# Start-up rework: the initial-state gate product is computed from unscaled weights in a spare part of a PSUM bank and added on the vector engine, with bias preparation moved to GpSimd

A Trainium2 kernel in raw Bass, reviewed for correctness before it was run.

## The reference

~~~python
import numpy as np
import jax
import jax.numpy as jnp
def _softmax(x, axis=-1):
    return jax.nn.softmax(x, axis=axis)
def _gelu(x):
    return jax.nn.gelu(x, approximate=True)
def _silu(x):
    return jax.nn.silu(x)
def _sigmoid(x):
    return jax.nn.sigmoid(x)
def _layernorm(x, axis=-1, eps=1e-05):
    m = jnp.mean(x, axis=axis, keepdims=True)
    v = jnp.var(x, axis=axis, keepdims=True)
    return (x - m) / jnp.sqrt(v + eps)
def _scatter_add(tgt, idx, src, axis=0):
    return tgt.at[idx].add(src)
def _segment_sum(src, seg, n):
    return jax.ops.segment_sum(src, seg, n)
kernel_name = 'mk_cond_resid_d2_seqx_r4_9b525d'
def setup_inputs(seed: int=0):
    np.random.seed(seed)
    _w = jnp.asarray
    def _rec_inputs():
        import jax
        import jax.numpy as jnp
        _rk = jax.random.key(seed)
        x = -0.000125 + 0.9999 * jax.random.normal(jax.random.fold_in(_rk, 1), (8, 256, 256), jnp.float32)
        _lenS = 256 - jax.random.randint(jax.random.fold_in(_rk, 7), (8,), 0, max(1, 256 // 4) + 1, jnp.int32)
        _lenS2 = 256 - jax.random.randint(jax.random.fold_in(_rk, 8), (8,), 0, max(1, 256 // 4) + 1, jnp.int32)
        cond_1024 = -0.00493535 + 1.00056 * jax.random.normal(jax.random.fold_in(_rk, 11), (8, 256), jnp.float32)
        return (x, cond_1024)
    x, cond_1024 = _rec_inputs()
    def _L0_cond_setup():
        import jax, jax.numpy as jnp
        import numpy as np
        def _lstm(x, h0, Wx, Wh, b):
            H = h0.shape[1]
            xW = jnp.einsum('ntd,dk->ntk', x, Wx) + b
            c0 = jnp.zeros_like(h0)
            def step(carry, xw_t):
                prev_h, prev_c = carry
                a = xw_t + prev_h @ Wh
                i = jax.nn.sigmoid(a[:, :H])
                f = jax.nn.sigmoid(a[:, H:2 * H])
                o = jax.nn.sigmoid(a[:, 2 * H:3 * H])
                g = jnp.tanh(a[:, 3 * H:])
                next_c = f * prev_c + i * g
                next_h = o * jnp.tanh(next_c)
                return ((next_h, next_c), next_h)
            _, hs = jax.lax.scan(step, (h0, c0), jnp.swapaxes(xW, 0, 1))
            return jnp.swapaxes(hs, 0, 1)
        key = jax.random.key(seed)
        k_x, k_h0, k_wx, k_wh = jax.random.split(key, 4)
        N, T, D, H = (64, 128, 256, 256)
        x = jax.random.normal(k_x, (N, T, D), dtype=jnp.float32)
        h0 = jax.random.normal(k_h0, (N, H), dtype=jnp.float32)
        Wx = jax.random.normal(k_wx, (D, 4 * H), dtype=jnp.float32) / jnp.sqrt(jnp.float32(D))
        Wh = jax.random.normal(k_wh, (H, 4 * H), dtype=jnp.float32) / jnp.sqrt(jnp.float32(H))
        b = jnp.zeros((4 * H,), dtype=jnp.float32)
        return {'x': x, 'h0': h0, 'Wx': Wx, 'Wh': Wh, 'b': b}
    _L0_cond_all = _L0_cond_setup()
    _L0_cond_in = {k: v for k, v in _L0_cond_all.items() if k in ('Wx', 'Wh', 'b')}
    del _L0_cond_all
    def _L1_cond_setup():
        import jax, jax.numpy as jnp
        import numpy as np
        IN_FEATURES = 256
        OUT_FEATURES = 256
        BATCH = 32
        SEQ = 256
        EPS = 1e-08
        key = jax.random.key(seed)
        k1, k2, k3 = jax.random.split(key, 3)
        Efou = jax.random.normal(k1, (BATCH, SEQ, IN_FEATURES), dtype=jnp.float32)
        y = jax.random.normal(k2, (BATCH, IN_FEATURES), dtype=jnp.float32)
        weight = jax.random.normal(k3, (IN_FEATURES, OUT_FEATURES), dtype=jnp.float32)
        return {'Efou': Efou, 'y': y, 'weight': weight}
    _L1_cond_all = _L1_cond_setup()
    _L1_cond_in = {k: v for k, v in _L1_cond_all.items() if k in ('weight',)}
    del _L1_cond_all
    return {'x': x, 'cond_1024': cond_1024, 'L0_cond_Wx': _L0_cond_in['Wx'], 'L0_cond_Wh': _L0_cond_in['Wh'], 'L0_cond_b': _L0_cond_in['b'], 'L1_cond_weight': _L1_cond_in['weight']}
def reference(x, cond_1024, L0_cond_Wx, L0_cond_Wh, L0_cond_b, L1_cond_weight):
    import jax
    import jax.numpy as jnp
    def _L0_cond_ref(x, h0, Wx, Wh, b):
        import jax, jax.numpy as jnp
        import numpy as np
        def _lstm(x, h0, Wx, Wh, b):
            H = h0.shape[1]
            xW = jnp.einsum('ntd,dk->ntk', x, Wx) + b
            c0 = jnp.zeros_like(h0)
            def step(carry, xw_t):
                prev_h, prev_c = carry
                a = xw_t + prev_h @ Wh
                i = jax.nn.sigmoid(a[:, :H])
                f = jax.nn.sigmoid(a[:, H:2 * H])
                o = jax.nn.sigmoid(a[:, 2 * H:3 * H])
                g = jnp.tanh(a[:, 3 * H:])
                next_c = f * prev_c + i * g
                next_h = o * jnp.tanh(next_c)
                return ((next_h, next_c), next_h)
            _, hs = jax.lax.scan(step, (h0, c0), jnp.swapaxes(xW, 0, 1))
            return jnp.swapaxes(hs, 0, 1)
        return _lstm(x, h0, Wx, Wh, b)
    def _L1_cond_ref(Efou, y, weight):
        import jax, jax.numpy as jnp
        import numpy as np
        IN_FEATURES = 256
        OUT_FEATURES = 256
        BATCH = 32
        SEQ = 256
        EPS = 1e-08
        scale = 1.0 / np.sqrt(np.float32(weight.shape[0]))
        ys = y * scale
        d = jax.lax.rsqrt(jnp.einsum('bi,io->bo', ys * ys, weight * weight) + EPS)
        out = jnp.einsum('bsi,io->bso', Efou * ys[:, None, :], weight) * d[:, None, :]
        return out
    x = x + _L0_cond_ref(x, cond_1024, L0_cond_Wx, L0_cond_Wh, L0_cond_b)
    x = x + _L1_cond_ref(x, cond_1024, L1_cond_weight)
    return x
_drawn_inputs = setup_inputs
def setup_inputs(seed=0):
    import zlib
    import numpy as np
    out = dict(_drawn_inputs(seed))
    spreads = {'L0_cond_b': (0.0, 0.1)}
    factors = {}
    for name, (base, spread) in spreads.items():
        noise = np.random.default_rng([zlib.crc32(name.encode()), seed]).standard_normal(out[name].shape)
        drawn = base * np.exp(spread * noise) if base else spread * noise
        out[name] = jnp.asarray(drawn.astype(out[name].dtype))
    for name, factor in factors.items():
        out[name] = (out[name] * factor).astype(out[name].dtype)
    return out
~~~

## The kernel before

This version passed the check below.

~~~python
import concourse.bass as bass
from concourse import mybir
from contextlib import ExitStack
F32 = mybir.dt.float32
F16 = mybir.dt.float16
BF16 = mybir.dt.bfloat16
I32 = mybir.dt.int32
ALU = mybir.AluOpType
ACT = mybir.ActivationFunctionType
AX = mybir.AxisListType
P = 128
BT = 16
GATES = 4
EPS = 1e-8
WIN = 4
L0 = 2
NEWTON = 4
WU = (7, 8, 6)
def lstm_modulated_residual(
    nc: bass.Bass,
    x: bass.AP,
    cond: bass.AP,
    Wx: bass.AP,
    Wh: bass.AP,
    b: bass.AP,
    W1: bass.AP,
    out: bass.AP,
):
    N, T, D = x.shape
    HID = D
    KC = D // P
    NB = T // BT
    G4 = GATES * HID
    assert N * BT == P and D == 2 * P and NB % 2 == 0 and NB >= 6
    HALVES = range(KC)
    IFO = 3 * HID
    ctx = ExitStack()
    with ctx:
        def sb(name, shape, dt=F32):
            return ctx.enter_context(nc.sbuf_tensor(name, shape, dt))
        def pb(name, shape, dt=F32):
            return ctx.enter_context(nc.psum_tensor(name, shape, dt))
        def sem(name):
            return ctx.enter_context(nc.semaphore(name))
        wx_sb = sb("wx_sb", [P, KC, G4])
        wh_sb = sb("wh_sb", [P, KC, G4])
        wh_hi = sb("wh_hi", [P, KC, G4], F16)
        wh_lo = sb("wh_lo", [P, KC, G4], F16)
        w1_sb = sb("w1_sb", [P, KC, D])
        w1_sq = sb("w1_sq", [P, KC, D])
        QUAD = 32
        ROWS = GATES * KC
        bias_rows = sb("bias_rows", [3 * QUAD, P])
        bias_rest = sb("bias_rest", [3 * QUAD, P])
        bias_parts = sb("bias_parts", [3 * QUAD, P], BF16)
        bias_sel = sb("bias_sel", [3 * QUAD, ROWS, P], BF16)
        warm = sb("warm", [P, 512], BF16)
        ident = sb("ident", [P, P])
        row_max = sb("row_max", [P, KC])
        all_max = sb("all_max", [P, KC])
        top = sb("top", [P, 1])
        max_pow2 = sb("max_pow2", [P, 1])
        scale_w = sb("scale_w", [P, 1])
        scale_ifo = sb("scale_ifo", [P, 1])
        scale_g = sb("scale_g", [P, 1])
        unscale = sb("unscale", [P, 1])
        cond_sb = sb("cond_sb", [N, D])
        condT = sb("condT", [P, KC, N])
        h0T = sb("h0T", [P, 2, KC, N])
        ys = sb("ys", [P, KC, N])
        ys_sq = sb("ys_sq", [P, KC, N])
        ys_rep = sb("ys_rep", [P, KC, BT, N])
        ys_sq_rep = sb("ys_sq_rep", [P, KC, BT, N])
        sq_sum = sb("sq_sum", [P, D])
        half_sum = sb("half_sum", [P, D])
        demod = sb("demod", [P, D])
        demod_sq = sb("demod_sq", [P, D])
        x_in = sb("x_in", [P, 2, D])
        XT = sb("XT", [P, 2, KC, BT, N])
        H_all = sb("H_all", [P, 2, KC, BT, N])
        XR = sb("XR", [P, KC, P])
        R = sb("R", [P, KC, P])
        Z = sb("Z", [P, KC, P])
        y_sb = sb("y_sb", [P, D])
        r_sb = sb("r_sb", [P, D])
        yd_sb = sb("yd_sb", [P, D])
        o_sb = sb("o_sb", [P, 2, D])
        tg = [[sb(f"tg{q}{h}", [P, 4, N]) for h in HALVES] for q in range(2)]
        to = [sb(f"to{q}", [P, KC, N]) for q in range(2)]
        uv = [[sb(f"uv{q}{h}", [P, 2, N]) for h in HALVES] for q in range(2)]
        tc = [[sb(f"tc{q}{h}", [P, N]) for h in HALVES] for q in range(2)]
        H_hi = [sb(f"H_hi{h}", [P, WIN, WIN, N], F16) for h in HALVES]
        H_lo = [sb(f"H_lo{h}", [P, WIN, WIN, N], F16) for h in HALVES]
        ifg_ps = [[pb(f"ifg_ps{q}{h}", [P, 4, BT, N]) for h in HALVES] for q in range(2)]
        o_ps = [pb(f"o_ps{q}", [P, 2 * KC, BT, N]) for q in range(2)]
        turn_ps = pb("turn_ps", [P, 512])
        xT_ps = turn_ps[:, 0:KC * P]
        r_ps = turn_ps[:, KC * P:2 * KC * P]
        y_ps = pb("y_ps", [P, 512])
        x_loaded = [sem(f"x_loaded{q}") for q in range(2)]
        wx_loaded = sem("wx_loaded")
        wh_loaded = [sem(f"wh_loaded{k}") for k in range(KC)]
        b_loaded = sem("b_loaded")
        w1_loaded = sem("w1_loaded")
        cond_loaded = sem("cond_loaded")
        out_stored = [sem(f"out_stored{q}") for q in range(2)]
        warm_set = sem("warm_set")
        bias_cleared = sem("bias_cleared")
        sel_zero = sem("sel_zero")
        sel_ready = sem("sel_ready")
        ident_zero = sem("ident_zero")
        ident_ready = sem("ident_ready")
        prep = sem("prep")
        max_ready = sem("max_ready")
        allmax_ready = sem("allmax_ready")
        unscale_ready = sem("unscale_ready")
        condT_ready = sem("condT_ready")
        ys_ready = sem("ys_ready")
        h0_ready = sem("h0_ready")
        wx_scaled = [sem(f"wx_scaled{k}") for k in range(KC)]
        bias_ready = sem("bias_ready")
        scale_ready = sem("scale_ready")
        hi_ready = sem("hi_ready")
        split_ready = sem("split_ready")
        c0_ready = sem("c0_ready")
        ysq_ready = sem("ysq_ready")
        norm_in = sem("norm_in")
        norm_sums = sem("norm_sums")
        sums_copied = sem("sums_copied")
        pool_prep = sem("pool_prep")
        gates_ready = [sem(f"gates_ready{h}") for h in HALVES]
        tg_ready = [sem(f"tg_ready{h}") for h in HALVES]
        o_summed = sem("o_summed")
        uv_ready = [sem(f"uv_ready{h}") for h in HALVES]
        c_ready = [sem(f"c_ready{h}") for h in HALVES]
        tc_ready = [sem(f"tc_ready{h}") for h in HALVES]
        hi_made = [sem(f"hi_made{h}") for h in HALVES]
        full_made = [sem(f"full_made{h}") for h in HALVES]
        lo_made = [sem(f"lo_made{h}") for h in HALVES]
        x_turned = sem("x_turned")
        XT_ready = sem("XT_ready")
        XR_ready = sem("XR_ready")
        R_ready = sem("R_ready")
        Z_ready = sem("Z_ready")
        l1_ready = sem("l1_ready")
        l1_copied = sem("l1_copied")
        yd_ready = sem("yd_ready")
        o_ready = sem("o_ready")
        x_rows = x.rearrange("s t d -> t s d")
        out_rows = out.rearrange("s t d -> t s d")
        w_view = "(k p) n -> p k n"
        XW_CHUNKS = GATES * 3
        block = ctx.enter_context(nc.Block())
        @block.sync
        def _(sp):
            def load_x(n, q):
                sp.dma_start(x_in[:, q, :], x_rows[bass.ds(n * BT, BT)]).then_inc(x_loaded[q], 16)
            def block_io(n, q, first=False, ahead=2):
                if ahead >= 2:
                    sp.wait_ge(x_turned, n + 1)
                    load_x(n + 2, q)
                if not first:
                    sp.wait_ge(o_ready, n)
                    sp.dma_start(out_rows[bass.ds((n - 1) * BT, BT)], o_sb[:, 1 - q, :]).then_inc(out_stored[1 - q], 16)
            for k in range(KC):
                sp.dma_start(wh_sb[:, k, :], Wh[k * P:(k + 1) * P, :]).then_inc(wh_loaded[k], 16)
            sp.dma_start(wx_sb[:], Wx.rearrange(w_view, p=P)).then_inc(wx_loaded, 16)
            load_x(1, 1)
            block_io(0, 0, first=True)
            block_io(1, 1)
            with sp.Fori(1, NB // 2 - 1) as j:
                block_io(2 * j, 0)
                block_io(2 * j + 1, 1)
            block_io(NB - 2, 0, ahead=1)
            block_io(NB - 1, 1, ahead=0)
            sp.wait_ge(o_ready, NB)
            sp.dma_start(out_rows[(NB - 1) * BT:], o_sb[:, 1, :]).then_inc(out_stored[1], 16)
            for q in range(2):
                sp.wait_ge(out_stored[q], 16 * NB // 2)
        @block.scalar
        def _(act):
            act.dma_start(cond_sb[:], cond).then_inc(cond_loaded, 16)
            act.dma_start(x_in[:, 0, :], x_rows[0:BT]).then_inc(x_loaded[0], 16)
            act.wait_ge(bias_cleared, 1)
            for i in range(3):
                act.dma_start(bias_rows[QUAD * i:QUAD * i + ROWS, :], b.rearrange("(r n) -> r n", n=P)).then_inc(b_loaded, 16)
            act.dma_start(w1_sb[:], W1.rearrange(w_view, p=P)).then_inc(w1_loaded, 16)
            def copy_xT(n, q, piece):
                w = KC * P // 4
                flat = XT[:, q].rearrange("p k t s -> p (k t s)")
                ins = nc.scalar.mul(flat[:, piece * w:(piece + 1) * w], xT_ps[:, piece * w:(piece + 1) * w], 2.0)
                if piece == 3:
                    ins.then_inc(XT_ready, 1)
            def copy_l1(piece):
                w = D // 4
                at = slice(piece % 4 * w, (piece % 4 + 1) * w)
                if piece < 4:
                    nc.scalar.copy(y_sb[:, at], y_ps[:, at])
                else:
                    ins = nc.scalar.mul(r_sb[:, at], r_ps[:, at], 0.5)
                    if piece == 7:
                        ins.then_inc(l1_copied, 1)
            def side(n, q, s, first=False, ahead=2):
                if first and s == 1:
                    act.wait_ge(norm_sums, 1)
                    nc.scalar.copy(sq_sum[:], y_ps[:, 0:D]).then_inc(sums_copied, 1)
                if not first and 7 <= s < 11:
                    if s == 7:
                        if not isinstance(n, int) or n > 1:
                            act.wait_ge(o_ready, n - 1)
                        act.wait_ge(l1_ready, n)
                    copy_l1(2 * (s - 7))
                    copy_l1(2 * (s - 7) + 1)
                if ahead >= 2 and 12 <= s < 14:
                    if s == 12:
                        act.wait_ge(XR_ready, n + 1)
                        act.wait_ge(x_turned, n + 3)
                    copy_xT(n + 2, q, 2 * (s - 12))
                    copy_xT(n + 2, q, 2 * (s - 12) + 1)
            def steps(n, q, **edge):
                for s in range(BT):
                    r = s % 2
                    for h in HALVES:
                        act.wait_ge(gates_ready[h], n * BT + s + 1)
                        nc.scalar.activation(tg[r][h][:, 0:3, :], ifg_ps[q][h][:, 0:3, s, :], ACT.Tanh,
                                             scale=unscale_reg).then_inc(tg_ready[h], 1)
                    act.wait_ge(o_summed, n * BT + s + 1)
                    nc.scalar.activation(to[r][:], o_ps[q][:, 0:KC, s, :], ACT.Tanh,
                                         scale=unscale_reg)
                    for h in HALVES:
                        act.wait_ge(c_ready[h], n * BT + s + 1)
                        nc.scalar.activation(tc[r][h][:], tg[1 - r][h][:, 3, :], ACT.Tanh,
                                             scale=0.5).then_inc(tc_ready[h], 1)
                    side(n, q, s, **edge)
            def first_x(n):
                act.wait_ge(x_turned, n + 1)
                for piece in range(4):
                    copy_xT(n, n, piece)
            first_x(0)
            act.wait_ge(wx_loaded, 16)
            act.wait_ge(scale_ready, 1)
            nc.scalar.mul(wx_sb[:, 0, 0:IFO], wx_sb[:, 0, 0:IFO], scale_ifo[:]).then_inc(wx_scaled[0], 1)
            nc.scalar.mul(wx_sb[:, 0, IFO:G4], wx_sb[:, 0, IFO:G4], scale_g[:]).then_inc(wx_scaled[0], 1)
            first_x(1)
            unscale_reg = ctx.enter_context(act.register("unscale_reg"))
            nc.scalar.reg_load(unscale_reg, unscale[0:1, 0:1].bitcast(I32))
            steps(0, 0, first=True)
            steps(1, 1)
            with act.Fori(1, NB // 2 - 1) as j:
                steps(2 * j, 0)
                steps(2 * j + 1, 1)
            steps(NB - 2, 0, ahead=1)
            steps(NB - 1, 1, ahead=0)
        @block.vector
        def _(dve):
            count = [0]
            def done(ins):
                count[0] += 1
                ins.then_inc(prep, 1)
                dve.wait_ge(prep, count[0])
            nc.vector.memset(warm[:], 0.0).then_inc(warm_set, 1)
            nc.vector.memset(bias_rows[:], 0.0).then_inc(bias_cleared, 1)
            for h in HALVES:
                nc.vector.memset(tg[0][h][:, 3, :], 0.0).then_inc(c0_ready, 1)
                for part in (H_hi, H_lo):
                    nc.vector.memset(part[h][:].rearrange("p w t s -> p (w t s)").bitcast(I32), 0).then_inc(c0_ready, 1)
            dve.wait_ge(condT_ready, 1)
            condT_ps = y_ps[:, 0:KC * N].rearrange("p (k s) -> p k s", k=KC)
            nc.vector.tensor_copy(condT[:], condT_ps)
            nc.vector.tensor_scalar(ys[:], condT_ps, float(D) ** -0.5, None, ALU.mult).then_inc(ys_ready, 1)
            dve.wait_ge(b_loaded, 48)
            done(nc.vector.tensor_copy(bias_parts[:], bias_rows[:]))
            done(nc.vector.tensor_tensor(bias_rest[:], bias_rows[:], bias_parts[:], ALU.subtract))
            second, third = slice(QUAD, 2 * QUAD), slice(2 * QUAD, 3 * QUAD)
            nc.vector.tensor_copy(bias_parts[second, :], bias_rest[second, :])
            done(nc.vector.tensor_copy(bias_parts[third, :], bias_rest[third, :]))
            done(nc.vector.tensor_tensor(bias_rest[third, :], bias_rest[third, :], bias_parts[third, :], ALU.subtract))
            done(nc.vector.tensor_copy(bias_parts[third, :], bias_rest[third, :]))
            for k in range(KC):
                dve.wait_ge(wh_loaded[k], 16)
                nc.vector.tensor_reduce(row_max[:, k:k + 1], wh_sb[:, k, :], AX.X, ALU.max,
                                        apply_absolute_value=True).then_inc(max_ready, 1)
            dve.wait_ge(allmax_ready, 1)
            done(nc.vector.tensor_reduce(top[:], all_max[:], AX.X, ALU.max))
            done(nc.vector.tensor_scalar(max_pow2[:].bitcast(I32), top[:].bitcast(I32), 0x7F800000, None, ALU.bitwise_and))
            done(nc.vector.tensor_scalar(unscale[:], max_pow2[:], 2.0 ** -30, 2.0 ** -14, ALU.max, ALU.mult))
            done(nc.vector.reciprocal(scale_w[:], unscale[:]))
            nc.vector.tensor_scalar(scale_ifo[:], scale_w[:], 0.25, None, ALU.mult)
            nc.vector.tensor_scalar(scale_g[:], scale_w[:], 0.5, None, ALU.mult).then_inc(scale_ready, 1)
            dve.wait_ge(scale_ready, 1)
            nc.vector.tensor_scalar(bias_parts[:], bias_parts[:], scale_w[0:3 * QUAD, :], None, ALU.mult).then_inc(bias_ready, 1)
            for v, scale in enumerate((scale_ifo, scale_g)):
                nc.vector.tensor_scalar(h0T[:, v], condT[:], scale[:], 2.0, ALU.mult, ALU.mult).then_inc(h0_ready, 1)
            dve.wait_ge(wx_loaded, 16)
            nc.vector.tensor_scalar(wx_sb[:, 1, 0:IFO], wx_sb[:, 1, 0:IFO], scale_ifo[:], None, ALU.mult).then_inc(wx_scaled[1], 1)
            nc.vector.tensor_scalar(wx_sb[:, 1, IFO:G4], wx_sb[:, 1, IFO:G4], scale_g[:], None, ALU.mult).then_inc(wx_scaled[1], 1)
            for cols, scale in ((slice(0, IFO), scale_ifo), (slice(IFO, G4), scale_g)):
                ins = nc.vector.tensor_scalar(wh_hi[:, :, cols], wh_sb[:, :, cols], scale[:], None, ALU.mult)
                ins.then_inc(hi_ready, 1)
            dve.wait_ge(hi_ready, 2)
            for cols, scale in ((slice(0, IFO), scale_ifo), (slice(IFO, G4), scale_g)):
                nc.vector.scalar_tensor_tensor(out=wh_lo[:, :, cols], in0=wh_sb[:, :, cols], scalar=scale[:],
                                               in1=wh_hi[:, :, cols], op0=ALU.mult,
                                               op1=ALU.subtract).then_inc(split_ready, 1)
            def cell(n, h, s):
                r = s % 2
                dve.wait_ge(tg_ready[h], n * BT + s + 1)
                nc.vector.scalar_tensor_tensor(out=uv[r][h][:], in0=tg[r][h][:, 0:2, :], scalar=1.0,
                                               in1=tg[r][h][:, 2:4, :], op0=ALU.add,
                                               op1=ALU.mult).then_inc(uv_ready[h], 1)
                dve.wait_ge(uv_ready[h], n * BT + s + 1)
                nc.vector.scalar_tensor_tensor(out=tg[1 - r][h][:, 3, :], in0=uv[r][h][:, 1, :], scalar=0.5,
                                               in1=uv[r][h][:, 0, :], op0=ALU.mult,
                                               op1=ALU.add).then_inc(c_ready[h], 1)
            def hidden_hi(n, h, s):
                r = s % 2
                dve.wait_ge(tc_ready[h], n * BT + s + 1)
                w = (s + 1) % WIN
                nc.vector.scalar_tensor_tensor(out=H_hi[h][:, w, w, :], in0=to[r][:, h, :], scalar=1.0, in1=tc[r][h][:],
                                               op0=ALU.add, op1=ALU.mult).then_inc(hi_made[h], 1)
            def hidden(n, q, h, s):
                r = s % 2
                nc.vector.scalar_tensor_tensor(out=H_all[:, q, h, s, :], in0=to[r][:, h, :], scalar=1.0, in1=tc[r][h][:],
                                               op0=ALU.add, op1=ALU.mult).then_inc(full_made[h], 1)
            def hidden_lo(n, q, h, s):
                w = (s + 1) % WIN
                dve.wait_ge(full_made[h], n * BT + s + 1)
                nc.vector.tensor_tensor(H_lo[h][:, w, w, :], H_all[:, q, h, s, :], H_hi[h][:, w, w, :],
                                        ALU.subtract).then_inc(lo_made[h], 1)
            def steps(n, q, first=False):
                for s in range(BT):
                    for h in HALVES:
                        cell(n, h, s)
                    if s == 0 and not first and not (isinstance(n, int) and n < 2):
                        dve.wait_ge(R_ready, n - 1)
                    hidden_hi(n, 0, s)
                    hidden(n, q, 0, s)
                    hidden_hi(n, 1, s)
                    hidden(n, q, 1, s)
                    hidden_lo(n, q, 0, s)
                    hidden_lo(n, q, 1, s)
            dve.wait_ge(c0_ready, 3 * KC)
            steps(0, 0, first=True)
            steps(1, 1)
            with dve.Fori(1, NB // 2 - 1) as j:
                steps(2 * j, 0)
                steps(2 * j + 1, 1)
            steps(NB - 2, 0)
            steps(NB - 1, 1)
            dve.wait_ge(XR_ready, NB)
            dve.wait_ge(l1_ready, NB - 1)
            for h in HALVES:
                dve.wait_ge(full_made[h], NB * BT)
            flat = "p k t s -> p (k t s)"
            Rf = R[:].rearrange("p k m -> p (k m)")
            nc.vector.tensor_tensor(Rf, H_all[:, 1].rearrange(flat), XR[:].rearrange("p k m -> p (k m)"),
                                    ALU.add).then_inc(R_ready, 1)
            dve.wait_ge(R_ready, NB)
            nc.vector.tensor_tensor(Z[:].rearrange("p k m -> p (k m)"), Rf, ys_rep[:].rearrange(flat),
                                    ALU.mult).then_inc(Z_ready, 1)
            dve.wait_ge(o_ready, NB - 1)
            dve.wait_ge(out_stored[1], 8 * (NB - 2))
            dve.wait_ge(l1_ready, NB)
            nc.vector.tensor_tensor(yd_sb[:], y_ps[:, 0:D], demod[:], ALU.mult).then_inc(yd_ready, 1)
            dve.wait_ge(yd_ready, NB)
            nc.vector.scalar_tensor_tensor(out=o_sb[:, 1, :], in0=r_ps, scalar=0.5, in1=yd_sb[:], op0=ALU.mult,
                                           op1=ALU.add).then_inc(o_ready, 1)
        @block.gpsimd
        def _(pool):
            nc.gpsimd.memset(ident[:], 0.0).then_inc(ident_zero, 1)
            pool.wait_ge(ident_zero, 1)
            nc.gpsimd.affine_select(out=ident[:], in_=ident[:], compare_op=ALU.not_equal, fill=1.0, base=0,
                                    pattern=[[-1, P]], channel_multiplier=1).then_inc(ident_ready, 1)
            nc.gpsimd.memset(bias_sel[:], 0.0).then_inc(sel_zero, 1)
            pool.wait_ge(sel_zero, 1)
            for g, (rows, factor) in enumerate((((0, 3 * KC), 0.5), ((3 * KC, ROWS), 1.0))):
                for i in range(3):
                    if i > 0:
                        pool.wait_ge(sel_ready, 3 * g + i)
                    part = bias_sel[:, rows[0]:rows[1], :]
                    nc.gpsimd.affine_select(out=part, in_=part, compare_op=ALU.not_equal, fill=factor,
                                            base=-QUAD * i - rows[0], pattern=[[-1, rows[1] - rows[0]], [0, P]],
                                            channel_multiplier=1).then_inc(sel_ready, 1)
            pool.wait_ge(max_ready, KC)
            nc.gpsimd.partition_all_reduce(all_max[:], row_max[:], P, bass.bass_isa.ReduceOp.max).then_inc(allmax_ready, 1)
            count = [0]
            def done(ins):
                count[0] += 1
                ins.then_inc(pool_prep, 1)
                pool.wait_ge(pool_prep, count[0])
            pool.wait_ge(ys_ready, 1)
            done(nc.gpsimd.tensor_tensor(ys_sq[:], ys[:], ys[:], ALU.mult))
            for k in range(KC):
                nc.gpsimd.tensor_copy(ys_sq_rep[:, k], ys_sq[:, k:k + 1, :].to_broadcast([P, BT, N])).then_inc(norm_in, 1)
            pool.wait_ge(w1_loaded, 16)
            nc.gpsimd.tensor_tensor(w1_sq[:], w1_sb[:], w1_sb[:], ALU.mult).then_inc(norm_in, 1)
            for k in range(KC):
                nc.gpsimd.tensor_scalar(ys_rep[:, k], ys[:, k:k + 1, :].to_broadcast([P, BT, N]), 0.5, None,
                                        ALU.mult).then_inc(ysq_ready, 1)
            def modulate(n, q):
                pool.wait_ge(XT_ready, n + 2)
                for h in HALVES:
                    pool.wait_ge(full_made[h], (n + 1) * BT)
                if not isinstance(n, int) or n > 0:
                    pool.wait_ge(l1_ready, n)
                flat = "p k t s -> p (k t s)"
                Rf = R[:].rearrange("p k m -> p (k m)")
                pool.wait_ge(XR_ready, n + 1)
                nc.gpsimd.tensor_tensor(Rf, H_all[:, q].rearrange(flat), XR[:].rearrange("p k m -> p (k m)"),
                                        ALU.add).then_inc(R_ready, 1)
                pool.wait_ge(R_ready, n + 1)
                nc.gpsimd.tensor_tensor(Z[:].rearrange("p k m -> p (k m)"), Rf, ys_rep[:].rearrange(flat),
                                        ALU.mult).then_inc(Z_ready, 1)
                keep_x(1 - q)
            def keep_x(q):
                nc.gpsimd.tensor_copy(XR[:].rearrange("p k m -> p (k m)"),
                                      XT[:, q].rearrange("p k t s -> p (k t s)")).then_inc(XR_ready, 1)
            def finish(n, q):
                pool.wait_ge(l1_copied, n + 1)
                nc.gpsimd.tensor_tensor(yd_sb[:], y_sb[:], demod[:], ALU.mult).then_inc(yd_ready, 1)
                pool.wait_ge(yd_ready, n + 1)
                if not isinstance(n, int) or n > 1:
                    pool.wait_ge(out_stored[q], 8 * (n - q))
                nc.gpsimd.tensor_tensor(o_sb[:, q, :], yd_sb[:], r_sb[:], ALU.add).then_inc(o_ready, 1)
            pool.wait_ge(XT_ready, 1)
            keep_x(0)
            pool.wait_ge(ysq_ready, 2)
            pool.wait_ge(sums_copied, 1)
            done(nc.gpsimd.tensor_scalar(sq_sum[:], sq_sum[:], EPS, None, ALU.add))
            nc.gpsimd.tensor_scalar(half_sum[:], sq_sum[:], 0.5, None, ALU.mult)
            done(nc.gpsimd.tensor_scalar(demod[:].bitcast(I32), sq_sum[:].bitcast(I32), -0.5, float(0x5F3759DF), ALU.mult, ALU.add))
            for _ in range(NEWTON):
                done(nc.gpsimd.tensor_tensor(demod_sq[:], demod[:], demod[:], ALU.mult))
                done(nc.gpsimd.tensor_tensor(demod_sq[:], demod_sq[:], half_sum[:], ALU.mult))
                done(nc.gpsimd.tensor_scalar(demod_sq[:], demod_sq[:], -1.0, 1.5, ALU.mult, ALU.add))
                done(nc.gpsimd.tensor_tensor(demod[:], demod[:], demod_sq[:], ALU.mult))
            for n in range(2):
                modulate(n, n)
                finish(n, n)
            with pool.Fori(1, NB // 2 - 1) as j:
                for q in range(2):
                    modulate(2 * j + q, q)
                    finish(2 * j + q, q)
            modulate(NB - 2, 0)
            finish(NB - 2, 0)
        @block.tensor
        def _(pe):
            def turn_x(n, q):
                pe.wait_ge(x_loaded[q], 8 * (n - q) + 16)
                for k in range(KC):
                    ins = nc.tensor.transpose(xT_ps[:, k * P:(k + 1) * P], x_in[:, q, k * P:(k + 1) * P], ident[:])
                ins.then_inc(x_turned, 1)
            def gate_at(q, h, gate):
                col = (0, 1, 3, 2)[gate] * HID + h * P
                to = ifg_ps[q][h][:, gate] if gate < 3 else o_ps[q][:, h]
                return to, slice(col, col + P)
            def opens_bank(h, gate):
                return gate == 0 or (gate == 3 and h == 0)
            def gates_from_x(q, piece, clear=True):
                h, rest = divmod(piece, GATES * KC)
                gate, k = divmod(rest, KC)
                to, cols = gate_at(q, h, gate)
                return nc.tensor.matmul(to.rearrange("p t s -> p (t s)"), wx_sb[:, k, cols],
                                 XT[:, q, k].rearrange("p t s -> p (t s)"),
                                 start=clear and k == 0 and opens_bank(h, gate), stop=True,
                                 skip_group_check=True)
            def gates_from_bias(q, piece, clear=False):
                h, gate = divmod(piece, GATES)
                to, _ = gate_at(q, h, gate)
                row = (0, 1, 3, 2)[gate] * KC + h
                nc.tensor.matmul(to.rearrange("p t s -> p (t s)"), bias_parts[:], bias_sel[:, row, :],
                                 start=clear and opens_bank(h, gate), stop=True, skip_group_check=True)
            def l1_product(k, half):
                cols = slice(half * P, (half + 1) * P)
                nc.tensor.matmul(y_ps[:, cols], Z[:, k], w1_sb[:, k, cols], start=(k == 0), stop=(k == KC - 1))
            def l1_turn():
                for k in range(KC):
                    ins = nc.tensor.transpose(r_ps[:, k * P:(k + 1) * P], R[:, k], ident[:])
                ins.then_inc(l1_ready, 1)
            XP = KC * GATES * KC
            def side(n, q, s, first=False, ahead=2):
                if ahead >= 1:
                    if s == 0:
                        pe.wait_ge(XT_ready, n + 2)
                    gates_from_x(1 - q, s)
                    if s >= BT // 2:
                        gates_from_bias(1 - q, s - BT // 2)
                if ahead >= 2 and s == 11:
                    if not first:
                        pe.wait_ge(l1_copied, n)
                    turn_x(n + 2, q)
                if not first:
                    if s == L0:
                        pe.wait_ge(Z_ready, n)
                    if L0 <= s < L0 + 4:
                        l1_product((s - L0) % 2, (s - L0) // 2)
                    if s == L0 + 4:
                        l1_turn()
            def recurrence(n, q, s):
                t = n * BT + s
                window = slice(s - s % WIN, s - s % WIN + WIN)
                def products(k, h, part, w, gates=range(3)):
                    for gate in gates:
                        to, cols = gate_at(q, h, gate)
                        ins = nc.tensor.matmul(to[:, window, :], w[:, k, cols], part[k][:, s % WIN],
                                               start=False, stop=True, skip_group_check=True)
                    return ins
                def hi_products(k, h):
                    products(k, h, H_hi, wh_hi)
                    products(k, h, H_hi, wh_lo)
                pe.wait_ge(hi_made[0], t)
                hi_products(0, 0)
                pe.wait_ge(tg_ready[1], t)
                hi_products(0, 1)
                pe.wait_ge(hi_made[1], t)
                hi_products(1, 0)
                pe.wait_ge(lo_made[0], t)
                products(0, 0, H_lo, wh_hi)
                pe.wait_ge(lo_made[1], t)
                products(1, 0, H_lo, wh_hi).then_inc(gates_ready[0], 1)
                products(0, 1, H_lo, wh_hi)
                hi_products(1, 1)
                products(1, 1, H_lo, wh_hi).then_inc(gates_ready[1], 1)
                for k in range(KC):
                    for part, w in ((H_hi, wh_hi), (H_hi, wh_lo), (H_lo, wh_hi)):
                        for h in HALVES:
                            ins = products(k, h, part, w, [3])
                ins.then_inc(o_summed, 1)
            def steps(n, q, **edge):
                for s in range(BT):
                    if s == 1 and edge.get("first"):
                        pe.wait_ge(split_ready, 2)
                    if s > 0 or not edge.get("first"):
                        recurrence(n, q, s)
                    side(n, q, s, **edge)
            def from_h0(h, gate):
                to, cols = gate_at(0, h, gate)
                for k in range(KC):
                    nc.tensor.matmul(to[:, 0, :], wh_sb[:, k, cols], h0T[:, gate == 2, k], start=False, stop=True,
                                     skip_group_check=True)
            def warm_up(times):
                for _ in range(times):
                    nc.tensor.matmul(o_ps[1].rearrange("p a t s -> p (a t s)")[:], warm[:, 0:P], warm[:], start=True, stop=True)
            pe.wait_ge(warm_set, 1)
            warm_up(WU[0])
            pe.wait_ge(ident_ready, 1)
            pe.wait_ge(cond_loaded, 16)
            for k in range(KC):
                ins = nc.tensor.transpose(y_ps[:, k * N:(k + 1) * N], cond_sb[:, k * P:(k + 1) * P], ident[0:N, 0:N])
            ins.then_inc(condT_ready, 1)
            turn_x(0, 0)
            warm_up(WU[1])
            pe.wait_ge(XT_ready, 1)
            turn_x(1, 1)
            warm_up(WU[2])
            pe.wait_ge(sel_ready, 6)
            pe.wait_ge(bias_ready, 1)
            for row in range(ROWS):
                gates_from_bias(0, row, clear=True)
            pe.wait_ge(h0_ready, 2)
            for gate in range(GATES):
                for h in HALVES:
                    from_h0(h, gate)
            for k in range(KC):
                for gate in range(GATES):
                    pe.wait_ge(wx_scaled[k], 2)
                    for h in HALVES:
                        ins = gates_from_x(0, (GATES * h + gate) * KC + k, clear=False)
                        if k == KC - 1 and gate == 2:
                            ins.then_inc(gates_ready[h], 1)
            ins.then_inc(o_summed, 1)
            pe.wait_ge(norm_in, 3)
            for k in range(KC):
                ins = nc.tensor.matmul(y_ps[:, 0:D], ys_sq_rep[:, k].rearrange("p t s -> p (t s)"), w1_sq[:, k],
                                       start=(k == 0), stop=(k == KC - 1))
            ins.then_inc(norm_sums, 1)
            steps(0, 0, first=True)
            steps(1, 1)
            with pe.Fori(1, NB // 2 - 1) as j:
                steps(2 * j, 0)
                steps(2 * j + 1, 1)
            steps(NB - 2, 0, ahead=1)
            steps(NB - 1, 1, ahead=0)
            pe.wait_ge(Z_ready, NB)
            pe.wait_ge(l1_copied, NB - 1)
            for half in range(2):
                for k in range(KC):
                    l1_product(k, half)
            l1_turn()
_INS = ['x', 'cond_1024', 'L0_cond_Wx', 'L0_cond_Wh', 'L0_cond_b', 'L1_cond_weight']
_OUTS = [((8, 256, 256), 'float32')]
def kernel(**inputs):
    import numpy as _np
    import concourse.bacc as _bacc
    from concourse import mybir as _mybir
    from concourse.bass_utils import run_bass_kernel_spmd as _run
    nc = _bacc.Bacc("TRN2", target_bir_lowering=False, num_devices=1)
    arrays, args = {}, []
    for name in _INS:
        a = _np.ascontiguousarray(inputs[name])
        arrays[f"in_{name}_dram"] = a
        args.append(nc.dram_tensor(f"in_{name}_dram", a.shape, _mybir.dt.from_np(a.dtype), kind="ExternalInput").ap())
    for i, (shape, dtype) in enumerate(_OUTS):
        dt = _mybir.dt.from_np(_np.dtype(dtype))
        args.append(nc.dram_tensor(f"out_{i}_dram", shape, dt, kind="ExternalOutput").ap())
    lstm_modulated_residual(nc, *args)
    r = _run(nc, [arrays], core_ids=[0])
    got = tuple(r.results[0][f"out_{i}_dram"] for i in range(len(_OUTS)))
    return got[0]
~~~

## The change

The change shortens the prologue before the first LSTM step. The product of the initial hidden state with Wh no longer waits for the power-of-two weight scale. It runs as soon as Wh and the transposed condition arrive, goes into free columns of `y_ps`, is scaled into `h0_gates`, and is added to the x and bias gates in `first_gates` for step 0. Splitting the bias into bf16 parts moves from the vector engine to GpSimd and the bias loads move to the sync queue, while fewer warm-up matmuls fill the tensor engine's gaps.

~~~diff
--- before.py
+++ after.py
@@ -14,9 +14,9 @@
 EPS = 1e-8
 WIN = 4
 L0 = 2
 NEWTON = 4
-WU = (7, 8, 6)
+WU = (7, 2, 1, 1)
 def lstm_modulated_residual(
     nc: bass.Bass,
     x: bass.AP,
     cond: bass.AP,
@@ -64,10 +64,11 @@
         scale_ifo = sb("scale_ifo", [P, 1])
         scale_g = sb("scale_g", [P, 1])
         unscale = sb("unscale", [P, 1])
         cond_sb = sb("cond_sb", [N, D])
-        condT = sb("condT", [P, KC, N])
         h0T = sb("h0T", [P, 2, KC, N])
+        first_gates = sb("first_gates", [P, KC, GATES, N])
+        h0_gates = sb("h0_gates", [P, KC, GATES, N])
         ys = sb("ys", [P, KC, N])
         ys_sq = sb("ys_sq", [P, KC, N])
         ys_rep = sb("ys_rep", [P, KC, BT, N])
         ys_sq_rep = sb("ys_sq_rep", [P, KC, BT, N])
@@ -96,8 +97,10 @@
         turn_ps = pb("turn_ps", [P, 512])
         xT_ps = turn_ps[:, 0:KC * P]
         r_ps = turn_ps[:, KC * P:2 * KC * P]
         y_ps = pb("y_ps", [P, 512])
+        condT_ps = y_ps[:, 0:KC * N].rearrange("p (k s) -> p k s", k=KC)
+        h0_ps = y_ps[:, D:D + KC * GATES * N].rearrange("p (h g s) -> p h g s", h=KC, g=GATES)
         x_loaded = [sem(f"x_loaded{q}") for q in range(2)]
         wx_loaded = sem("wx_loaded")
         wh_loaded = [sem(f"wh_loaded{k}") for k in range(KC)]
         b_loaded = sem("b_loaded")
@@ -116,8 +119,11 @@
         unscale_ready = sem("unscale_ready")
         condT_ready = sem("condT_ready")
         ys_ready = sem("ys_ready")
         h0_ready = sem("h0_ready")
+        h0_summed = sem("h0_summed")
+        h0_scaled = sem("h0_scaled")
+        first_summed = sem("first_summed")
         wx_scaled = [sem(f"wx_scaled{k}") for k in range(KC)]
         bias_ready = sem("bias_ready")
         scale_ready = sem("scale_ready")
         hi_ready = sem("hi_ready")
@@ -163,8 +169,11 @@
                     sp.wait_ge(o_ready, n)
                     sp.dma_start(out_rows[bass.ds((n - 1) * BT, BT)], o_sb[:, 1 - q, :]).then_inc(out_stored[1 - q], 16)
             for k in range(KC):
                 sp.dma_start(wh_sb[:, k, :], Wh[k * P:(k + 1) * P, :]).then_inc(wh_loaded[k], 16)
+            sp.wait_ge(bias_cleared, 1)
+            for i in range(3):
+                sp.dma_start(bias_rows[QUAD * i:QUAD * i + ROWS, :], b.rearrange("(r n) -> r n", n=P)).then_inc(b_loaded, 16)
             sp.dma_start(wx_sb[:], Wx.rearrange(w_view, p=P)).then_inc(wx_loaded, 16)
             load_x(1, 1)
             block_io(0, 0, first=True)
             block_io(1, 1)
@@ -180,11 +189,8 @@
         @block.scalar
         def _(act):
             act.dma_start(cond_sb[:], cond).then_inc(cond_loaded, 16)
             act.dma_start(x_in[:, 0, :], x_rows[0:BT]).then_inc(x_loaded[0], 16)
-            act.wait_ge(bias_cleared, 1)
-            for i in range(3):
-                act.dma_start(bias_rows[QUAD * i:QUAD * i + ROWS, :], b.rearrange("(r n) -> r n", n=P)).then_inc(b_loaded, 16)
             act.dma_start(w1_sb[:], W1.rearrange(w_view, p=P)).then_inc(w1_loaded, 16)
             def copy_xT(n, q, piece):
                 w = KC * P // 4
                 flat = XT[:, q].rearrange("p k t s -> p (k t s)")
@@ -219,14 +225,17 @@
                     copy_xT(n + 2, q, 2 * (s - 12) + 1)
             def steps(n, q, **edge):
                 for s in range(BT):
                     r = s % 2
+                    very_first = edge.get("first") and s == 0
                     for h in HALVES:
                         act.wait_ge(gates_ready[h], n * BT + s + 1)
-                        nc.scalar.activation(tg[r][h][:, 0:3, :], ifg_ps[q][h][:, 0:3, s, :], ACT.Tanh,
+                        gates = first_gates[:, h, 0:3] if very_first else ifg_ps[q][h][:, 0:3, s, :]
+                        nc.scalar.activation(tg[r][h][:, 0:3, :], gates, ACT.Tanh,
                                              scale=unscale_reg).then_inc(tg_ready[h], 1)
                     act.wait_ge(o_summed, n * BT + s + 1)
-                    nc.scalar.activation(to[r][:], o_ps[q][:, 0:KC, s, :], ACT.Tanh,
+                    gates = first_gates[:, :, 3] if very_first else o_ps[q][:, 0:KC, s, :]
+                    nc.scalar.activation(to[r][:], gates, ACT.Tanh,
                                          scale=unscale_reg)
                     for h in HALVES:
                         act.wait_ge(c_ready[h], n * BT + s + 1)
                         nc.scalar.activation(tc[r][h][:], tg[1 - r][h][:, 3, :], ACT.Tanh,
@@ -264,19 +273,11 @@
                 nc.vector.memset(tg[0][h][:, 3, :], 0.0).then_inc(c0_ready, 1)
                 for part in (H_hi, H_lo):
                     nc.vector.memset(part[h][:].rearrange("p w t s -> p (w t s)").bitcast(I32), 0).then_inc(c0_ready, 1)
             dve.wait_ge(condT_ready, 1)
-            condT_ps = y_ps[:, 0:KC * N].rearrange("p (k s) -> p k s", k=KC)
-            nc.vector.tensor_copy(condT[:], condT_ps)
+            for v, factor in enumerate((0.5, 1.0)):
+                nc.vector.tensor_scalar(h0T[:, v], condT_ps, factor, None, ALU.mult).then_inc(h0_ready, 1)
             nc.vector.tensor_scalar(ys[:], condT_ps, float(D) ** -0.5, None, ALU.mult).then_inc(ys_ready, 1)
-            dve.wait_ge(b_loaded, 48)
-            done(nc.vector.tensor_copy(bias_parts[:], bias_rows[:]))
-            done(nc.vector.tensor_tensor(bias_rest[:], bias_rows[:], bias_parts[:], ALU.subtract))
-            second, third = slice(QUAD, 2 * QUAD), slice(2 * QUAD, 3 * QUAD)
-            nc.vector.tensor_copy(bias_parts[second, :], bias_rest[second, :])
-            done(nc.vector.tensor_copy(bias_parts[third, :], bias_rest[third, :]))
-            done(nc.vector.tensor_tensor(bias_rest[third, :], bias_rest[third, :], bias_parts[third, :], ALU.subtract))
-            done(nc.vector.tensor_copy(bias_parts[third, :], bias_rest[third, :]))
             for k in range(KC):
                 dve.wait_ge(wh_loaded[k], 16)
                 nc.vector.tensor_reduce(row_max[:, k:k + 1], wh_sb[:, k, :], AX.X, ALU.max,
                                         apply_absolute_value=True).then_inc(max_ready, 1)
@@ -287,22 +288,29 @@
             done(nc.vector.reciprocal(scale_w[:], unscale[:]))
             nc.vector.tensor_scalar(scale_ifo[:], scale_w[:], 0.25, None, ALU.mult)
             nc.vector.tensor_scalar(scale_g[:], scale_w[:], 0.5, None, ALU.mult).then_inc(scale_ready, 1)
             dve.wait_ge(scale_ready, 1)
-            nc.vector.tensor_scalar(bias_parts[:], bias_parts[:], scale_w[0:3 * QUAD, :], None, ALU.mult).then_inc(bias_ready, 1)
-            for v, scale in enumerate((scale_ifo, scale_g)):
-                nc.vector.tensor_scalar(h0T[:, v], condT[:], scale[:], 2.0, ALU.mult, ALU.mult).then_inc(h0_ready, 1)
             dve.wait_ge(wx_loaded, 16)
             nc.vector.tensor_scalar(wx_sb[:, 1, 0:IFO], wx_sb[:, 1, 0:IFO], scale_ifo[:], None, ALU.mult).then_inc(wx_scaled[1], 1)
             nc.vector.tensor_scalar(wx_sb[:, 1, IFO:G4], wx_sb[:, 1, IFO:G4], scale_g[:], None, ALU.mult).then_inc(wx_scaled[1], 1)
             for cols, scale in ((slice(0, IFO), scale_ifo), (slice(IFO, G4), scale_g)):
                 ins = nc.vector.tensor_scalar(wh_hi[:, :, cols], wh_sb[:, :, cols], scale[:], None, ALU.mult)
                 ins.then_inc(hi_ready, 1)
+            dve.wait_ge(h0_summed, 1)
+            nc.vector.tensor_scalar(h0_gates[:], h0_ps, scale_w[:], None, ALU.mult).then_inc(h0_scaled, 1)
+            dve.wait_ge(h0_scaled, 1)
             dve.wait_ge(hi_ready, 2)
             for cols, scale in ((slice(0, IFO), scale_ifo), (slice(IFO, G4), scale_g)):
                 nc.vector.scalar_tensor_tensor(out=wh_lo[:, :, cols], in0=wh_sb[:, :, cols], scalar=scale[:],
                                                in1=wh_hi[:, :, cols], op0=ALU.mult,
                                                op1=ALU.subtract).then_inc(split_ready, 1)
+            for h in HALVES:
+                dve.wait_ge(first_summed, h + 1)
+                nc.vector.tensor_tensor(first_gates[:, h, 0:3], h0_gates[:, h, 0:3], ifg_ps[0][h][:, 0:3, 0, :],
+                                        ALU.add).then_inc(gates_ready[h], 1)
+            dve.wait_ge(first_summed, 3)
+            nc.vector.tensor_tensor(first_gates[:, :, 3], h0_gates[:, :, 3], o_ps[0][:, 0:KC, 0, :],
+                                    ALU.add).then_inc(o_summed, 1)
             def cell(n, h, s):
                 r = s % 2
                 dve.wait_ge(tg_ready[h], n * BT + s + 1)
                 nc.vector.scalar_tensor_tensor(out=uv[r][h][:], in0=tg[r][h][:, 0:2, :], scalar=1.0,
@@ -387,8 +395,18 @@
             def done(ins):
                 count[0] += 1
                 ins.then_inc(pool_prep, 1)
                 pool.wait_ge(pool_prep, count[0])
+            pool.wait_ge(b_loaded, 48)
+            done(nc.gpsimd.tensor_copy(bias_parts[:], bias_rows[:]))
+            done(nc.gpsimd.tensor_tensor(bias_rest[:], bias_rows[:], bias_parts[:], ALU.subtract))
+            second, third = slice(QUAD, 2 * QUAD), slice(2 * QUAD, 3 * QUAD)
+            nc.gpsimd.tensor_copy(bias_parts[second, :], bias_rest[second, :])
+            done(nc.gpsimd.tensor_copy(bias_parts[third, :], bias_rest[third, :]))
+            done(nc.gpsimd.tensor_tensor(bias_rest[third, :], bias_rest[third, :], bias_parts[third, :], ALU.subtract))
+            done(nc.gpsimd.tensor_copy(bias_parts[third, :], bias_rest[third, :]))
+            pool.wait_ge(scale_ready, 1)
+            nc.gpsimd.tensor_scalar(bias_parts[:], bias_parts[:], scale_w[0:3 * QUAD, :], None, ALU.mult).then_inc(bias_ready, 1)
             pool.wait_ge(ys_ready, 1)
             done(nc.gpsimd.tensor_tensor(ys_sq[:], ys[:], ys[:], ALU.mult))
             for k in range(KC):
                 nc.gpsimd.tensor_copy(ys_sq_rep[:, k], ys_sq[:, k:k + 1, :].to_broadcast([P, BT, N])).then_inc(norm_in, 1)
@@ -455,22 +473,22 @@
                 to = ifg_ps[q][h][:, gate] if gate < 3 else o_ps[q][:, h]
                 return to, slice(col, col + P)
             def opens_bank(h, gate):
                 return gate == 0 or (gate == 3 and h == 0)
-            def gates_from_x(q, piece, clear=True):
+            def gates_from_x(q, piece):
                 h, rest = divmod(piece, GATES * KC)
                 gate, k = divmod(rest, KC)
                 to, cols = gate_at(q, h, gate)
                 return nc.tensor.matmul(to.rearrange("p t s -> p (t s)"), wx_sb[:, k, cols],
                                  XT[:, q, k].rearrange("p t s -> p (t s)"),
-                                 start=clear and k == 0 and opens_bank(h, gate), stop=True,
+                                 start=k == 0 and opens_bank(h, gate), stop=True,
                                  skip_group_check=True)
-            def gates_from_bias(q, piece, clear=False):
+            def gates_from_bias(q, piece):
                 h, gate = divmod(piece, GATES)
                 to, _ = gate_at(q, h, gate)
                 row = (0, 1, 3, 2)[gate] * KC + h
-                nc.tensor.matmul(to.rearrange("p t s -> p (t s)"), bias_parts[:], bias_sel[:, row, :],
-                                 start=clear and opens_bank(h, gate), stop=True, skip_group_check=True)
+                return nc.tensor.matmul(to.rearrange("p t s -> p (t s)"), bias_parts[:], bias_sel[:, row, :],
+                                 start=False, stop=True, skip_group_check=True)
             def l1_product(k, half):
                 cols = slice(half * P, (half + 1) * P)
                 nc.tensor.matmul(y_ps[:, cols], Z[:, k], w1_sb[:, k, cols], start=(k == 0), stop=(k == KC - 1))
             def l1_turn():
@@ -532,13 +550,12 @@
                         pe.wait_ge(split_ready, 2)
                     if s > 0 or not edge.get("first"):
                         recurrence(n, q, s)
                     side(n, q, s, **edge)
-            def from_h0(h, gate):
-                to, cols = gate_at(0, h, gate)
-                for k in range(KC):
-                    nc.tensor.matmul(to[:, 0, :], wh_sb[:, k, cols], h0T[:, gate == 2, k], start=False, stop=True,
-                                     skip_group_check=True)
+            def from_h0(h, gate, k):
+                _, cols = gate_at(0, h, gate)
+                return nc.tensor.matmul(h0_ps[:, h, gate], wh_sb[:, k, cols], h0T[:, gate == 2, k],
+                                 start=(k == 0 and h == 0 and gate == 0), stop=True, skip_group_check=True)
             def warm_up(times):
                 for _ in range(times):
                     nc.tensor.matmul(o_ps[1].rearrange("p a t s -> p (a t s)")[:], warm[:, 0:P], warm[:], start=True, stop=True)
             pe.wait_ge(warm_set, 1)
@@ -547,30 +564,38 @@
             pe.wait_ge(cond_loaded, 16)
             for k in range(KC):
                 ins = nc.tensor.transpose(y_ps[:, k * N:(k + 1) * N], cond_sb[:, k * P:(k + 1) * P], ident[0:N, 0:N])
             ins.then_inc(condT_ready, 1)
-            turn_x(0, 0)
             warm_up(WU[1])
+            pe.wait_ge(h0_ready, 2)
+            for k in range(KC):
+                pe.wait_ge(wh_loaded[k], 16)
+                for h in HALVES:
+                    for gate in range(GATES):
+                        ins = from_h0(h, gate, k)
+                    if k == KC - 1 and h == KC - 1:
+                        ins.then_inc(h0_summed, 1)
+                    warm_up(WU[2])
+                if k == 0:
+                    turn_x(0, 0)
             pe.wait_ge(XT_ready, 1)
             turn_x(1, 1)
-            warm_up(WU[2])
+            warm_up(WU[3])
+            for gate in range(GATES):
+                pe.wait_ge(wx_scaled[0], 2 if gate == 2 else 1)
+                for h in HALVES:
+                    gates_from_x(0, (GATES * h + gate) * KC)
+            pe.wait_ge(wx_scaled[1], 2)
             pe.wait_ge(sel_ready, 6)
             pe.wait_ge(bias_ready, 1)
-            for row in range(ROWS):
-                gates_from_bias(0, row, clear=True)
-            pe.wait_ge(h0_ready, 2)
-            for gate in range(GATES):
-                for h in HALVES:
-                    from_h0(h, gate)
-            for k in range(KC):
-                for gate in range(GATES):
-                    pe.wait_ge(wx_scaled[k], 2)
-                    for h in HALVES:
-                        ins = gates_from_x(0, (GATES * h + gate) * KC + k, clear=False)
-                        if k == KC - 1 and gate == 2:
-                            ins.then_inc(gates_ready[h], 1)
-            ins.then_inc(o_summed, 1)
+            for gates in ([(0, 0), (0, 1), (0, 2)], [(1, 0), (1, 1), (1, 2)], [(0, 3), (1, 3)]):
+                for h, gate in gates:
+                    gates_from_x(0, (GATES * h + gate) * KC + 1)
+                for h, gate in gates:
+                    ins = gates_from_bias(0, GATES * h + gate)
+                ins.then_inc(first_summed, 1)
             pe.wait_ge(norm_in, 3)
+            pe.wait_ge(h0_scaled, 1)
             for k in range(KC):
                 ins = nc.tensor.matmul(y_ps[:, 0:D], ys_sq_rep[:, k].rearrange("p t s -> p (t s)"), w1_sq[:, k],
                                        start=(k == 0), stop=(k == KC - 1))
             ins.then_inc(norm_sums, 1)
~~~

## The check

The check is the build for the chip, then a run in the instruction-level simulator with its race detector on. The run must end, and the outputs must be finite and agree with the reference within bounds. The ways it can end:

A. it passes
B. a data race: two accesses to the same memory (SBUF, PSUM or DRAM) that nothing orders, a PSUM bank conflict among them
C. a semaphore race: a wait that different increments can meet, or an increment or clear that is not ordered with a wait and can change what the wait sees
D. deadlock or hang: instructions wait on each other for ever, whether the build finds the cycle, the simulator stops, or the run times out
E. NaN or inf turns up in an output or on the way
F. wrong values: finite, but they differ from the reference by more than the check allows
G. a read of memory that was never written or still holds another tile's data, or an access out of bounds
H. the build refuses the kernel: no space, an operand or instruction that the hardware rules do not allow, or a check of the builder such as low-precision accumulation
I. the chip stops the program with an error

## The review, before the run

**Least trusted place: the `y_ps` bank during the h0 product.**
- `y_ps` is `[P, 512]` fp32, which is exactly one 2 KiB bank. `condT_ps` is columns 0:16 and the new `h0_ps` is columns 256:320 of that same bank, on all 128 partitions.
- After `condT_ready`, the vector engine issues three reads of `condT_ps`: two `tensor_scalar` into `h0T`, each incrementing `h0_ready`, and then `ys`, which increments `ys_ready`.
- The tensor engine runs `warm_up(WU[1])`, then `pe.wait_ge(h0_ready, 2)` and `pe.wait_ge(wh_loaded[k], 16)`, and writes `h0_ps`.
- `h0_ready` reaches 2 when the second read ends. The third read comes later in vector program order and is covered only by `ys_ready` or by the increment of a later vector instruction, for none of which the tensor engine waits here.
- `wh_loaded` comes from a sync-queue DMA and says nothing about `ys`. The `x_loaded[0]` wait in `turn_x(0, 0)` does not either.
- So a tensor-engine write and a vector read of one bank, in the same quadrants, are unordered. The Trainium skill's PSUM page counts this as a collision even at disjoint columns.
- In the old version, the next tensor write to this bank waited for `norm_in` 3, which follows GpSimd's `ys_ready` wait. The new early write bypasses that chain.
- The two warm-up matmuls probably hide the overlap in time, but they are not an ordering. Values would survive: `start` clears bits, not data, and the columns are disjoint.
- Elsewhere the code does guard banks. `pe.wait_ge(l1_copied, n)` precedes `turn_x`, and the new `pe.wait_ge(h0_scaled, 1)` precedes the norm product.

**Checked and found safe**
- **h0 accumulation:** only the first `from_h0` has `start`. All 8 slots of k=0 therefore overwrite and k=1 adds. The interleaved `warm_up` and `turn_x` use other banks.
- **h0 read-out:** `h0_summed` orders the products before the scaling. `h0_scaled` orders the scaling before the norm product clears the bank.
- **First-step banks:** `first_summed` reaches 1, 2 and 3 after the h=0, h=1 and o groups. Each vector read touches a bank the tensor engine has already left. The next write to `ifg_ps[0]` waits for `hi_made[0]` ≥ 1.
- **Gate bank opening:** the k=0 x product opens each `ifg_ps[0][h]` at gate 0 and `o_ps[0]` at gate 3, h=0. The k=1 and bias products then add.
- **`wx_scaled[0]`:** the i, f and o columns need count 1 and g needs count 2, matching the scalar engine's order.
- **`gates_ready`, `o_summed`:** one vector increment replaces one tensor increment at t=0. The tensor increment for t=1 follows `hi_made`, hence the scalar engine's t=0 waits, so counts and order hold.
- **Bias on GpSimd:** `b_loaded` 48 is three DMAs of 16. The one copy without its own increment (second quadrant) is covered by the next `done`, as `half_sum` already is. `scale_ready` covers `scale_w`, and `bias_ready` covers the tensor read.
- **Deadlock:** - **Deadlock:** besides `warm_set` and `ident_ready`, the h0 product needs only the condition, Wh and the first x. The vector engine's `h0_summed` wait comes after `scale_ready` and `wx_scaled[1]`. GpSimd finishes the max reduction before waiting for `scale_ready`. No cycle found.
- **Numerics:** `h0T` factors 0.5 and 1.0, later times `scale_w`, equal the old `scale_ifo`·2 and `scale_g`·2. Column 0 of `ifg_ps[0]` lacks the h0 term, but nobody reads it after step 0.
- **Shapes and initialisation:** `h0_ps`, `h0_gates` and `first_gates` agree as h, gate, s, and all 64 columns are written. The vector adds take one PSUM input each. `condT` has no remaining user, and `WU` has four entries.

The remaining doubt is whether the detector judges banks by ordering or by simulated overlap. The wait that would close the gap, on `ys_ready` before the first `from_h0`, is absent.

Chances: A 0.30, B 0.59, C 0.02, D 0.02, E 0.01, F 0.02, G 0.01, H 0.02, I 0.01.

Forecast: B

## The result

The version failed with a data race.

~~~text
PsumBankConflict: PSUM bank conflict (core 0): PE WRITE(y_ps) and the earlier DVE READ(y_ps) both use PSUM bank 7, partitions 0-31, and nothing orders them: the earlier instruction is DVE instruction #11 and engine PE is only synchronized with DVE instructions through #10. Two engines may not access one 2048-byte PSUM bank within the same 32-partition quadrant at the same time, reads included and whether or not their bytes overlap (here partitions 0-127 on DVE and 0-127 on PE): the bank is one single-ported RAM per partition and the hardware does not arbitrate. On trn2 the NEFF runs to completion and NRT reports TRAINIUM_NC_ERROR_TYPE_PSUM_COLLISION (NRT_EXEC_COMPLETED_WITH_ERR, code 1004), a colliding read can return corrupted data and a colliding Activation or DVE write is mostly dropped; measured for every pairing of a PE write, an Activation read or write and a DVE read or write in one block, clean across quadrants and across banks. Order the two with a semaphore wait, or put them on different banks. (neuron-cc's scheduler fences such pairs, in a pass concourse does not run; Tile serializes the accesses to each PSUM bank.)
Prior Instruction I-1278 : DVE TensorScalarPtr out=[dt.float32@ys_set:[[16, 128], [1, 16]]] in=[dt.float32@y_ps_set:[[512, 128], [1, 16]], 0.0625] op0=AluOpType.mult reverse0=False op1=AluOpType.bypass reverse1=False apply_transpose=False is_tensor_scalar_addr=False is_scalar_tensor_tensor=False is_tensor_tensor_scan=False negate_second_output=False  update:S[ys_ready]++1
Current Instruction I-3342 :  PE Matmult wait:S[wh_loaded0]>=16 out=[dt.float32@y_ps_set+256:[[512, 128], [1, 8]]] in=[dt.float32@h0T_set:[[32, 128], [1, 8]], dt.float32@wh_sb_set:[[2048, 128], [1, 128]]] start_tensor_calc=True stop_tensor_calc=True tile_size=(128, 128) tile_position=(0, 0) 
~~~

## The repair

A later version passed the same check. Against the failing version:

~~~diff
--- before.py
+++ after.py
@@ -274,9 +274,9 @@
                 for part in (H_hi, H_lo):
                     nc.vector.memset(part[h][:].rearrange("p w t s -> p (w t s)").bitcast(I32), 0).then_inc(c0_ready, 1)
             dve.wait_ge(condT_ready, 1)
+            nc.vector.tensor_scalar(ys[:], condT_ps, float(D) ** -0.5, None, ALU.mult).then_inc(ys_ready, 1)
             for v, factor in enumerate((0.5, 1.0)):
                 nc.vector.tensor_scalar(h0T[:, v], condT_ps, factor, None, ALU.mult).then_inc(h0_ready, 1)
-            nc.vector.tensor_scalar(ys[:], condT_ps, float(D) ** -0.5, None, ALU.mult).then_inc(ys_ready, 1)
             for k in range(KC):
                 dve.wait_ge(wh_loaded[k], 16)
                 nc.vector.tensor_reduce(row_max[:, k:k + 1], wh_sb[:, k, :], AX.X, ALU.max,
~~~

## Why

The fault turns on the order of these two lines on the vector engine, shown as the failing version had them:

`nc.vector.tensor_scalar(h0T[:, v], condT_ps, factor, None, ALU.mult).then_inc(h0_ready, 1)`
`nc.vector.tensor_scalar(ys[:], condT_ps, float(D) ** -0.5, None, ALU.mult).then_inc(ys_ready, 1)`

The first stands in a loop of two trips, so `h0_ready` reaches 2 when the second `h0T` write completes. The `ys` instruction comes after it and also reads `condT_ps`, which is columns 0:16 of `y_ps`.

On the tensor engine, `pe.wait_ge(h0_ready, 2)` is followed by `pe.wait_ge(wh_loaded[k], 16)`, and then by the first `from_h0`. That matmul writes `h0_ps`, which starts at column 256 of the same `y_ps`. `y_ps` is `[P, 512]` in fp32, one whole 2 KiB bank, and both sides cover all 128 partitions.

The tool's numbers fit, counting vector instructions from one and leaving waits out:
- `warm` and `bias_rows` memsets: 1 and 2.
- Three memsets for each of two halves: 3 to 8.
- Two `h0T` writes: 9 and 10.
- `ys`: 11.

The tensor engine is synchronized through #10 by `h0_ready`, and the conflicting read is #11. The printed prior instruction writes `ys_set` with factor 0.0625, which is 256 to the power -0.5. The printed matmul writes `y_ps_set+256` and waits on `wh_loaded0`. With `start_tensor_calc=True`, it is the product for k=0, h=0, gate 0.

The earlier kernel had the same `ys` read of PSUM but no fault. The next tensor-engine write to `y_ps` there came after `pe.wait_ge(norm_in, 3)`, and GpSimd raises `norm_in` only after `pool.wait_ge(ys_ready, 1)`. The change put a new write to that bank ahead of that chain. It also turned `h0T`, formerly made from the SBUF copy `condT`, into a direct reader of the bank, with two reads in place of the one that made the copy.

The repair moves the single `ys` line ahead of the `h0T` loop. The last vector read of `condT_ps` is then the one that brings `h0_ready` to 2. The existing wait therefore covers all three reads, because the vector engine runs its queue in order. This cures the fault and does more than silence the check. No wait, bank or arithmetic changes. `ys_ready` simply fires earlier, and GpSimd's wait on it still holds. The cost is that `h0T` starts one small instruction later.

Nothing else in the change is touched by the repair: the bias work on GpSimd, the move of the bias loads, `first_gates`, `first_summed` and the warm-up counts all stay. The later version passed with them in place, so they did not fail this check.

A wait such as `pe.wait_ge(ys_ready, 1)` before the first `from_h0` should order the two as well (not run). The tool reports a missing ordering. It does not show whether the two accesses overlapped in simulated time.

## On a chip

It can do harm: the Trainium skill's page "PSUM — Partial Sum Buffer" measures a tensor-engine write and a vector read in one bank and quadrant as a `PSUM_COLLISION`, with status 1004 and mostly wrong data for the reader, even at disjoint columns. Here the damaged read would feed `ys`, and so the second layer. Whether the two would overlap on a given run depends on timing that nothing shown measures.

## The review in hindsight

The review was right. The deciding step was to list every reader of the bank and ask which semaphore covers the last one: "`h0_ready` reaches 2 when the second read ends. The third read comes later in vector program order and is covered only by `ys_ready` or by the increment of a later vector instruction". It also found why the old version was safe, namely that the `norm_in` chain passes through `ys_ready`.

One statement is wrong: "Values would survive: `start` clears bits, not data, and the columns are disjoint." That argument covers accumulation bits and addresses only. The same review had already said that disjoint columns still collide, and on the chip a colliding read can return wrong data, so `ys` would not be safe.

The 0.30 left for a pass rested on whether the detector judges by ordering. The message says outright that "nothing orders them".

## What to carry to other kernels

When a change puts a new result into spare columns of a PSUM bank already in use, list every access to the whole bank by other engines, and do not stop at those to the same columns. For each new write, check, engine by engine, that a semaphore it waits on is raised, directly or through a chain of waits, by the last of those accesses that should come before it in that engine's order, or by a later compute instruction or drain of that engine (a trailing nop alone does not count); a count raised by an earlier instruction leaves the later ones uncovered. If several reads of one bank sit together on an in-order engine, putting the signalling read last lets one wait cover them all, as the repair did.
